# A change to a kernel

A Trainium2 kernel in Tile. Each change is traced through the code before it is run; then its result is given, and at the end why.

## The inputs

From the reference program:

~~~python
kernel_name = 'mk_adj_preln_d2_adj_512_122af1'
def setup_inputs(seed: int = 0):
    np.random.seed(seed)
    _w = jnp.asarray
    def _rec_inputs():
        import jax
        import jax.numpy as jnp
        _gk = jax.random.key(seed)
        x = -0.0002928 + 1 * jax.random.normal(jax.random.fold_in(_gk, 1), (3327, 512), jnp.float32)
        _a = jax.random.bernoulli(jax.random.fold_in(_gk, 2), 0.00480914, (3327, 3327))
        _a = jnp.logical_or(_a, jnp.swapaxes(_a, -1, -2))
        _a = jnp.logical_or(_a, jnp.eye(3327, dtype=bool))
        _af = _a.astype(jnp.float32)
        _af = _af * jax.random.uniform(jax.random.fold_in(_gk, 3), (3327, 3327), jnp.float32, 0.05, 5.41998)
        adj = _af
        return x, adj
    x, adj = _rec_inputs()
    def _L0_gnn_setup():
        import jax, jax.numpy as jnp
        import numpy as np
        N = 8192
        D = 512
        key = jax.random.key(seed)
        ks = jax.random.split(key, 6)
        s = 1.0 / np.sqrt(D)
        return {'x': jax.random.normal(ks[0], (N, D), jnp.float32), 'spatial_encoding': jax.random.normal(ks[1], (N, N), jnp.float32), 'edge_encoding': jax.random.normal(ks[2], (N, N), jnp.float32), 'Wq': jax.random.normal(ks[3], (D, D), jnp.float32) * s, 'bq': jnp.zeros((D,), jnp.float32), 'Wk': jax.random.normal(ks[4], (D, D), jnp.float32) * s, 'bk': jnp.zeros((D,), jnp.float32), 'Wv': jax.random.normal(ks[5], (D, D), jnp.float32) * s, 'bv': jnp.zeros((D,), jnp.float32)}
    _L0_gnn_all = _L0_gnn_setup()
    _L0_gnn_in = {k: v for k, v in _L0_gnn_all.items() if k in ('Wq', 'bq', 'Wk', 'bk', 'Wv', 'bv', )}
    del _L0_gnn_all
    def _L1_gnn_setup():
        import jax, jax.numpy as jnp
        import numpy as np
        N = 4096
        D_IN = 512
        D_OUT = 512
        key = jax.random.key(seed)
        k1, k2, k3 = jax.random.split(key, 3)
        X = jax.random.normal(k1, (N, D_IN), dtype=jnp.float32)
        A = jax.random.uniform(k2, (N, N), dtype=jnp.float32)
        W = jax.random.normal(k3, (D_OUT, D_IN), dtype=jnp.float32) * (1.0 / np.sqrt(D_IN))
        return {'X': X, 'A': A, 'W': W}
    _L1_gnn_all = _L1_gnn_setup()
    _L1_gnn_in = {k: v for k, v in _L1_gnn_all.items() if k in ('W', )}
    del _L1_gnn_all
    return {
        "x": x,
        "adj": adj,
        "L0_gnn_Wq": _L0_gnn_in["Wq"],
        "L0_gnn_bq": _L0_gnn_in["bq"],
        "L0_gnn_Wk": _L0_gnn_in["Wk"],
        "L0_gnn_bk": _L0_gnn_in["bk"],
        "L0_gnn_Wv": _L0_gnn_in["Wv"],
        "L0_gnn_bv": _L0_gnn_in["bv"],
        "L1_gnn_W": _L1_gnn_in["W"],
    }
~~~

## The kernel

This version passes the check below. Parts that the changes do not touch are left out, as marked.

~~~python
import itertools
import math
from contextlib import ExitStack, contextmanager
import concourse.bass as bass
import concourse.tile as tile
from concourse import mybir
from concourse.masks import make_identity
from concourse._compat import with_exitstack
F32 = mybir.dt.float32
AF = mybir.ActivationFunctionType
ALU = mybir.AluOpType
AX = mybir.AxisListType
P = 128
# ... lines 14 to 17 left out
ORDER = ("p5", "p1", "p6", "p7", "p2", "p3", "p4")
B_OF = {"p1": "B11", "p2": "B21", "p3": "B22", "p4": "T4", "p5": "T1", "p6": "T2", "p7": "T3"}
A_OF = {"p1": "A11", "p2": "A12", "p3": "S4", "p4": "A22", "p5": "S1", "p6": "S2", "p7": "S3"}
SUMS = ("S3", "S1", "S2", "S4")
HALF = 13
# ... lines 23 to 25 left out
H = tuple(n * P for n in HT)
Q = tuple(n * P // 2 for n in HT)
ROW = tuple(STRIPS[s] + y * HT[s] + k for y in range(2) for s in range(2) for k in range(HT[s]))
@with_exitstack
def graph_layers_kernel(
    ctx: ExitStack,
    tc: tile.TileContext,
    x: bass.AP,
    adjT: bass.AP,
    wq: bass.AP,
    wk: bass.AP,
    wvT: bass.AP,
    bq: bass.AP,
    bv: bass.AP,
    w1T: bass.AP,
    out: bass.AP,
    bad: bass.AP,
):
    nc = tc.nc
    N = out.shape[0]
    NP, D = x.shape
    DC = D // P
    NT = NP // P
    scale = 1.0 / math.sqrt(D)
    E = D // 2
    def pieces(n):
        m = n - n % 16
        return [(0, m), (m, n)] if m and m < n else [(0, n)]
    def store(dst, src, n, queue=nc.gpsimd):
        for a, z in pieces(n):
            queue.dma_start(dst[a:z], src[a:z])
    arena = ctx.enter_context(tc.tile_pool(name="arena", bufs=1))
    banks = ctx.enter_context(tc.tile_pool(name="banks", bufs=1, space=bass.MemoryType.PSUM))
    def large(k, shape, name):
        return arena.tile(shape, F32, name=name, tag=f"large{k}")
    def mid(k, shape, name):
        return arena.tile(shape, F32, name=name, tag=f"mid{k}")
    def half(k, shape, name):
        return arena.tile(shape, F32, name=name, tag=f"half{k}")
    def bank(k, name):
        return banks.tile([P, BW], F32, name=name, tag=f"bank{k}")
    def ring(*slots):
        turn = itertools.cycle(slots)
        def take(shape, name):
            kind, k = next(turn)
            return kind(k, shape, name)
        return take
    @contextmanager
    def in_order(*engines):
        traced = nc.cur_bb.bb.instructions
        before = traced[-1]
        yield
        begin = next(k for k in reversed(range(len(traced))) if traced[k] is before) + 1
        last = {}
        for ins in traced[begin:]:
            if ins.engine in engines:
                if ins.engine in last:
                    tc.add_manual_dep(ins, last[ins.engine].name,
                                      mybir.DependencyInfo(mybir.DependencyClass.NoSync, mybir.DependencyReason.DATA),
                                      reason="in_order")
                last[ins.engine] = ins
    const = ctx.enter_context(tc.tile_pool(name="const", bufs=1))
    dram = ctx.enter_context(tc.tile_pool(name="dram", bufs=1, space=bass.MemoryType.DRAM))
    small = ctx.enter_context(tc.tile_pool(name="small", bufs=4))
    ident = const.tile([P, P], F32, name="ident")
    make_identity(nc, ident)
    mhalf = const.tile([P, 1], F32, name="mhalf")
    nc.vector.memset(mhalf, -0.5)
    ones = const.tile([P, 1], F32, name="ones")
    nc.vector.memset(ones, 1.0)
    pad = const.tile([P, 1], F32, name="pad")
    nc.vector.memset(pad, 0.0)
    if N < NP:
        nc.gpsimd.affine_select(pad, pad, pattern=[[0, 1]], compare_op=ALU.is_gt, fill=-1000.0,
                                base=N - (NT - 1) * P, channel_multiplier=-1)
    padding = const.tile([P, 1], F32, name="padding")
    nc.vector.tensor_scalar(padding, pad, -1e-3, None, op0=ALU.mult)
    bq_sb = const.tile([P, DC], F32, name="bq_sb")
    tot = const.tile([P, NT], F32, name="tot")
    E_AT = {"A12": 0, "A22": 1, "A11": 2, "S1": 3, "S3": 4, "S2": 5, "S4": 6}
    qd = dram.tile([P, DC, NP], F32, name="qd")
    pd = [[dram.tile([P, len(E_AT), H[s]], F32, name=f"p{s}_{t}") for t in range(HALF)] for s in range(2)]
    sumd = [[dram.tile([P, len(SUMS), H[s]], F32, name=f"sum{s}_{t}") for t in range(HALF)] for s in range(2)]
    totd = dram.tile([1, NP], F32, name="totd")
    x1d = [dram.tile([P, D], F32, name=f"x1d{i}") for i in range(NT)]
# ... lines 111 to 119 stand in the diff
        yield nc.vector.tensor_add(b[5], b[3], b[4])
        yield nc.vector.tensor_sub(b[6], b[1], b[3])
        yield nc.vector.tensor_sub(b[7], b[2], b[5])
    def diagonal(a, r0, c0):
        lo, hi = max(r0, c0), min(r0 + P, c0 + a.shape[-1])
        return (slice(lo - c0, hi - c0), ident[:, lo - r0 : hi - r0]) if lo < hi else None
    def norm(src):
        st = small.tile([P, 6], F32, name="st")
        nc.vector.bn_stats(st, src)
        mv = small.tile([P, 2], F32, name="mv")
        nc.vector.bn_aggr(mv, st)
        ve = small.tile([P, 1], F32, name="ve")
        nc.vector.tensor_scalar(ve, mv[:, 1:2], EPS, None, op0=ALU.add)
        rstd = small.tile([P, 1], F32, name="rstd")
        nc.gpsimd.tensor_tensor(rstd, ve, mhalf, op=ALU.pow)
        def bias():
            nb = small.tile([P, 1], F32, name="nb")
            nc.vector.scalar_tensor_tensor(nb, mv[:, 0:1], -1.0, rstd, op0=ALU.mult, op1=ALU.mult)
            return nb
        return rstd, bias
    PACKS = ((0, 4), (4, 3), (7, 3), (10, 3))
    TURN = (1, 2, 0, 3)
    A = {"m1": 0, "p2": 1, "p4": 2, "p5": 3, "p6": 4, "p7": 5, "p3": 6}
    B = {"m1": 0, "p2": 2, "p3": 3, "p5": 4, "p6": 5, "p7": 6, "p4": 7}
    hp = [large(k, [P, 7, 2, n * P], f"hp{k}") for k, (_, n) in enumerate(PACKS)]
    def h_of(t, product, c):
        k = next(k for k, (a, n) in enumerate(PACKS) if a <= t < a + n)
        o = (t - PACKS[k][0]) * P
        return hp[k][:, A[product], c, o : o + P]
    def psum_ring(*ks):
        turn = itertools.cycle(ks)
        return lambda name: bank(next(turn), name)
    x_bank, y_bank, z_bank, tp_bank = psum_ring(0, 1), psum_ring(2, 3), psum_ring(4, 5), psum_ring(6, 7)
    class Chain:
        before = None
        def __init__(self, product, first, more, last):
            X, Y, Z = x_bank("X"), y_bank("Y"), z_bank("Z")
            product(Y, "m1", True)
            first(0, Y, -1)
            product(Z, "p5", True)
            first(3, Z, -1)
            product(X, "p2", True)
            more(0, X)
            product(Y, "p6", False)
            first(1, Y, -1)
            Chain.finish()
            product(Z, "p3", False)
            more(1, Z)
            product(Y, "p7", False)
            more(3, Y)
            def rest():
                product(Y, "p4", False)
                first(2, Y, 1)
                last()
            Chain.before = rest
        @staticmethod
        def finish():
            if Chain.before:
                Chain.before()
            Chain.before = None
    x_ring = ring(*((mid, k) for k in range(6, 15)), (half, 13), (half, 14))
    n_ring = ring(*((mid, k) for k in range(4)))
    def load_x(i, queue=nc.sync):
        xt = x_ring([P, D], "xt")
        queue.dma_start(xt, x[ROW[i] * P : (ROW[i] + 1) * P])
        return xt
    order = [(k, t + y * HALF) for k in TURN for t in range(PACKS[k][0], sum(PACKS[k])) for y in range(2)]
    def blocks(slots, name):
        return [b[:, k] for b in (half(j, [P, 2, 2, E], name) for j in slots) for k in range(2)]
    w_q, w_k = ([half(k, [P, 2, D], name) for k in slots] for name, slots in (("wq", (0, 1)), ("wk", (2, 3))))
    first = {}
    for c in range(DC):
        for w, src, queue in ((w_q, wq, nc.sync), (w_k, wk, nc.scalar)):
            queue.dma_start(w[c // 2][:, c % 2], src[c * P : (c + 1) * P])
        if c > 0:
            for (_, i), queue in zip(order[2 * c - 2 : 2 * c], (nc.sync, nc.scalar)):
                first[i] = load_x(i, queue)
    nc.sync.dma_start(bq_sb, bq)
    M = blocks(range(4, 8), "M")
    u = const.tile([P, DC], F32, name="u")
# ... lines 200 to 202 left out
    for _ in range(8):
# ... lines 204 to 209 left out
    for r in range(DC):
        for z in range(2):
            turned = -scale if r < 2 and z == 0 else scale
            nc.scalar.mul(M[2 * (r // 2) + z][:, r % 2], ps[r][:, z * E : (z + 1) * E], turned)
    nc.vector.scalar_tensor_tensor(M[4], M[0], -1.0, M[1], op0=ALU.mult, op1=ALU.subtract)
    for _ in four_differences(M, 1):
        pass
    def h_transposed(k):
        a, n = PACKS[k]
        for _, i in (o for o in order if o[0] == k):
            xt = first.pop(i) if i in first else load_x(i)
# ... lines 221 to 266 left out
    for k, then in itertools.zip_longest(TURN, TURN[1:]):
        if then is not None:
# ... lines 269 to 285 left out
    def more_queries(n, qt):
        wd = Q[groups[n][0]]
        qt += [half(k, [P, 2, Q[0]], "qt")[:, :, :wd] for k in q_slots[n % 2][4:]]
        for _ in four_differences(qt):
            yield
        nc.scalar.mul(qt[0], qt[0], -1.0)
        yield
# ... lines 293 to 300 left out
    class Pair:
# ... lines 302 to 306 left out
        def to(self, dst):
            return dst[self.s][self.t][:, :, self.c : self.c + self.wd]
        def sum_of_adjacency(self, m):
# ... lines 310 to 313 left out
            parts = ((0, 0), (0, 1)) if m == 0 else ((1, 1), (0, 1))
            nc.vector.tensor_add(o, *(g[k][:, y] for k, y in parts))
            for k, y in parts:
# ... lines 317 to 319 left out
            if m == 1:
                nc.gpsimd.dma_start(self.to(sumd)[:, 0:2], self.o)
        def multiply(self, qt):
# ... lines 323 to 328 left out
            def first(n, ps, sign):
                nc.vector.scalar_tensor_tensor(a[n], a[n], 2.0, ps[:, :wd], op0=ALU.mult,
                                               op1=ALU.add if sign > 0 else ALU.subtract)
                if n == 2:
                    nc.scalar.activation(g[1], g[1], AF.Exp, **({"bias": pad} if self.t == HALF - 1 else {}))
                    nc.gpsimd.dma_start(self.to(pd)[:, 0:2], g[1])
# ... lines 335 to 344 left out
        def s1(self):
            s1 = self.g[0][:, 1]
            nc.vector.tensor_add(s1, s1, self.g[1][:, 1])
            nc.gpsimd.dma_start(self.to(pd)[:, 2:4], self.g[0])
        def s2(self):
            nc.vector.tensor_add(self.e[:, 1], self.g[0][:, 0], self.g[0][:, 1])
            nc.gpsimd.dma_start(self.to(pd)[:, 4:6], self.e)
        def s4(self):
            self.last = fours[:, self.t % 2, : self.wd]
            nc.vector.tensor_add(self.last, self.e[:, 1], self.g[1][:, 0])
            nc.gpsimd.dma_start(self.to(pd)[:, 6], self.last)
# ... lines 356 to 363 left out
        def total(self, m, own=None):
            if self.t < HALF - 1:
                return
            acc, ps = Pair.acc, own or tp_bank("tot")
# ... lines 368 to 377 left out
    steps = [(n, t) for n in range(len(groups)) for t in range(HALF)]
    def fetch(k):
        if k < len(steps):
            pairs[k] = Pair(*steps[k])
    def beside_of(k):
        def on(j, what, *args):
            if 0 <= j < len(steps):
                getattr(pairs[j], what)(*args)
        def difference():
            if k < len(steps) and steps[k][1] >= 6:
# ... lines 388 to 398 left out
    for _ in more_queries(0, coming):
        pass
# ... lines 401 to 404 left out
    more_of = iter(())
    with in_order(*(e.engine for e in (nc.vector, nc.tensor, nc.gpsimd, nc.sync))):
        for k, (n, t) in enumerate(steps):
# ... lines 408 to 415 left out
        k = len(steps)
        beside = beside_of(k)
        for what in beside[:2]:
            what()
        Chain.finish()
        for what in (*beside[5:], *beside_of(k + 1)[:2]):
            what()
# ... lines 423 to 426 left out
    steps_of_scores = steps
    ROLE = {"p1": 0, "p6": 2, "p7": 4, "p5": 6, "p2": 7, "p3": 1, "p4": 5, "p8": 3}
    def seven():
        return {r: bank(ROLE[r], r) for r in ("p6", "p7", "p5", "p2", "p3", "p4", "p1")}
    verdict = []
    def judge():
# ... lines 433 to 447 left out
        verdict.append(ps)
    def judged():
        ps, one = verdict[0], small.tile([1, 4], F32, name="one")
        nc.vector.reduce_sum(one[:, 0:1], ps[:1, :NT], axis=AX.X)
        nc.vector.tensor_reduce(one[:, 1:2], ps[:1, P : 2 * P], axis=AX.X, op=ALU.max)
        nc.vector.tensor_reduce(one[:, 2:3], ps[:1, 2 * P : 3 * P], axis=AX.X, op=ALU.min)
        nc.vector.scalar_tensor_tensor(one[:, 3:4], one[:, 2:3], RATIO, one[:, 1:2], op0=ALU.mult, op1=ALU.is_ge)
        nc.vector.scalar_tensor_tensor(one[:, 3:4], one[:, 0:1], NT * P - 0.5, one[:, 3:4], op0=ALU.is_ge, op1=ALU.mult)
        nc.vector.tensor_scalar(bad, one[:, 3:4], 0.5, None, op0=ALU.is_lt)
# ... lines 457 to 467 left out
    def prepare():
        wv_w1.append(weights(wvT))
        bvs.append(half(11, [P, D], "bv_sb"))
        nc.sync.dma_start(bvs[0], bass.AP(tensor=bv.tensor, offset=bv.offset, ap=[[0, P], [1, D]]))
        LD = adjT.shape[1]
# ... lines 473 to 481 left out
    def other_weights():
        b11, b21, b22, t1, t2, t3 = blocks((11, 12, 13), "w1")
        b12, t4 = (mid(k, [P, 2, E], "w1") for k in (10, 11))
        W.extend((b11, b12, b21, b22, t1, t2, t3, t4))
        for z in range(2):
            for y in range(2):
                block = w1T[z * E : (z + 1) * E, y * E : (y + 1) * E]
                nc.sync.dma_start(W[2 * z + y], block.rearrange("(c p) e -> p c e", p=P))
        differences.append(four_differences(W))
    def difference():
        next(differences[0])
    def turn_sign():
        nc.scalar.mul(W[0], W[0], -1.0)
    nsd = const.tile([P, NT], F32, name="nsd")
    parts = {}
    def view(k, j):
        if k not in parts:
            n = PACKS[k][1]
            parts[k] = large(k, [P, n, 4, Q[0]], f"part{k}")
        return parts[k][:, j]
    def turns(*views):
        turn = itertools.cycle(views)
        return lambda: view(*next(turn))
    a_ring = turns((0, 0), (0, 1), (0, 2), (0, 3), (1, 0))
    o_ring3 = turns((1, 1), (1, 2), (2, 0))
    b_ring = ring(*((half, k) for k in (0, 1, 2, 3, 8, 9, 10)))
    r_ring = ring(*((half, k) for k in (4, 5, 6, 7)))
    cts = {}
    def set_up():
        free = [view(k, j)[:, 2 * m : 2 * m + 2] for k, j in ((2, 2), (3, 0), (3, 1), (3, 2)) for m in range(2)]
        free = [f.rearrange("p a w -> p (a w)") for f in free] + [mid(k, [P, H[0]], f"ct{k}") for k in range(10)]
        for s in range(2):
            cts[s] = [[free.pop()[:, : H[s]] for d in range(DC)] for y in range(2)]
        cts["to"] = [free.pop() for k in range(2)]
    spare = [(mid, k) for k in range(10, 15)]
    job_ring = ring(*spare[2:], (half, 14))
    x_slots = [lambda k=k: view(2, 1).rearrange("p a w -> p (a w)")[:, k * D : (k + 1) * D] for k in range(3)]
    x_slots = itertools.cycle([*x_slots, lambda: mid(10, [P, D], "xt")])
    h_ring = ring((mid, 11))
    ts_slots = [lambda k=k: view(2, 1).rearrange("p a w -> p (a w)")[:, k * D : (k + 1) * D] for k in range(3)]
    ts_slots = itertools.cycle([*ts_slots, *(lambda k=k: mid(k, [P, D], "ts") for k in range(12, 15))])
    xr_ring = ring(*spare[:3], (half, 14))
    out_ring = ring((half, 12), (half, 13), *spare[3:])
    xr_last = ring(*((half, k) for k in (4, 5, 6)))
    out_last = ring((half, 12), (half, 13), *spare[2:], (half, 14))
    def left(g, s, what, t):
        js = [HALF - 1] if t is None else [t, t + PAIRS]
        a = a_ring().rearrange("p a w -> p (a w)")[:, : len(js) * H[s]].rearrange("p (k w) -> p k w", k=len(js))
        diagonals = []
        for k, j in enumerate(js):
            if g == 0:
                nc.sync.dma_start(a[:, k], pd[s][j][:, E_AT[what], :])
                continue
            if what in SUMS:
                nc.sync.dma_start(a[:, k], sumd[s][j][:, SUMS.index(what), :])
                continue
            y, z = int(what[1]) - 1, int(what[2]) - 1
            r0, c0 = ROW[z * HALF + j] * P, STRIPS[s] * P + y * H[s]
            nc.sync.dma_start(a[:, k], adjT[r0 : r0 + P, c0 : c0 + H[s]])
            d = diagonal(a[:, k], r0, c0)
            if d:
                diagonals.append((a[:, k, d[0]], d[1]))
        return a.rearrange("p k (y w) -> p k y w", y=2), diagonals
    class Right:
        def __init__(self, g, r, t):
            self.g, self.r = g, r
            self.its = (HALF - 1,) if t is None else (t, t + PAIRS)
            self.n = len(self.its)
            self.t2 = t2d[g][PAIRS if t is None else t]
        def rows(self, dst, h, z):
            for k, i in enumerate(self.its):
                src = rowd[self.g][ROW[h * HALF + i]]
                nc.sync.dma_start(dst[:, k], src if z is None else src[:, z * E : (z + 1) * E])
        def load(self):
            n, r = self.n, self.r
            self.b = b_ring([P, 8, P], "b")
            self.own = self.b[:, 0 : 2 * n].rearrange("p (k z) e -> p k (z e)", k=n)
            if r in ("p5", "p6"):
                self.two = r_ring([P, 2, D], "rows")[:, :n]
                self.rows(self.two, 0, None)
            if r in ("p7", "p4"):
                self.one = r_ring([P, 2, E], "rows")[:, :n]
                if r == "p7":
                    self.rows(self.one, 1, 1)
                else:
                    nc.sync.dma_start(self.one, self.t2[:, 0 : 2 * n].rearrange("p (k z) e -> p k (z e)", k=n))
            if r != "p5":
                self.rows(self.own, *{"p1": (0, 0), "p6": (1, 1), "p7": (0, 1), "p2": (1, 0), "p3": (1, 1), "p4": (1, 0)}[r])
# ... lines 570 to 585 stand in the diff
        def load(self):
# ... lines 587 to 597 stand in the diff
                for k, (y, z) in enumerate(((0, 0), (0, 1), (1, 0), (1, 1))):
                    yield nc.tensor.matmul(ps[("p2", "p3", "p4", "p8")[k]][:, :w], b[:, z], a[:, 0, y],
                                           start=k == 3, stop=True)
                return
            o, first = self.o, [("p1", 0, a[:, 0, 0])]
            seven = [("p6", 5, o[:, 2]), ("p7", 6, o[:, 0]), ("p5", 4, o[:, 1]),
                     ("p2", 2, a[:, 1, 0]), ("p3", 3, o[:, 3]), ("p4", 7, a[:, 1, 1])]
            for r, i, m in seven + first if self.t == 0 else first + seven:
                yield nc.tensor.matmul(ps[r][:, :w], b[:, i], m, start=self.t == 0,
                                       stop=self.t == PAIRS - 1 and r in ("p1", "p5", "p6", "p7"))
    flags = []
    class Gather:
        def __init__(self, r, s, last):
            ct, hw, qw = cts[s], H[s], Q[s]
            def region(y, z):
                return [ct[y][2 * z + k] for k in range(2)]
            self.r, self.last, self.place = r, last, {"p5": (1, 1), "p1": (0, 0)}.get(r)
            self.to = region(*self.place) if self.place else [cts["to"][k][:, :hw] for k in range(2)]
            self.width = qw
            self.spots = ((0, slice(0, qw)), (1, slice(0, qw)), (0, slice(qw, hw)), (1, slice(qw, hw)))
            self.regions = [region(y, z) for y in range(2) for z in range(2)]
        def parts(self, of):
            return [of[k][:, w] for k, w in self.spots]
        def first(self, ps):
            p = {k: ps[k][:, : self.width] for k in ("p1", "p6", "p7", "p5")}
            c11, c12, c21, c22 = self.parts(self.to)
            nc.scalar.copy(c11, p["p1"])
            nc.vector.tensor_sub(c22, p["p6"], c11)
            nc.vector.tensor_add(c21, c22, p["p7"])
            nc.vector.tensor_sub(c12, c22, p["p5"])
            nc.vector.tensor_sub(c22, c21, p["p5"])
            if self.last:
                for o, c, op in zip(self.parts(self.regions[2]), (c11, c12, c21, c22), (ALU.add, ALU.subtract, ALU.add, ALU.add)):
                    nc.vector.tensor_tensor(o, o, c, op=op)
        def rest(self, ps):
            p = {k: ps[k][:, : self.width] for k in ("p2", "p3", "p4", "p8")}
            if self.last:
                flags.append(nc.values_load(bad, min_val=0, max_val=1))
                for o, k in zip(self.parts(self.regions[2]), p):
                    nc.vector.tensor_add(o, o, p[k])
                return
            c11, c12, c21, c22 = self.parts(self.to)
            nc.vector.tensor_add(c11, c11, p["p2"])
            nc.vector.tensor_sub(c12, p["p3"], c12)
            nc.vector.tensor_add(c21, c21, p["p4"])
            nc.vector.tensor_add(c22, c22, p["p8"])
        def settle(self):
# ... lines 645 to 658 stand in the diff
    class Job:
        def __init__(self, k, s, j):
            self.k, self.s, self.j = k, s, j
        def load(self):
            s, j, w = self.s, self.j, H[self.s]
            self.a, self.b = (job_ring([P, H[0]], "job")[:, :w] for _ in range(2))
            r0, c0 = ROW[self.k * HALF + j] * P, STRIPS[s] * P
            nc.sync.dma_start(self.a, sumd[s][j][:, 1 + self.k])
            nc.sync.dma_start(self.b, adjT[r0 : r0 + P, c0 : c0 + w])
            self.d = diagonal(self.b, r0, c0)
        def make(self):
            nc.vector.tensor_add(self.a, self.a, self.b)
            if self.d:
                nc.vector.tensor_add(self.a[:, self.d[0]], self.a[:, self.d[0]], self.d[1])
            nc.gpsimd.dma_start(sumd[self.s][self.j][:, 2 + self.k], self.a)
    def times_weights(i, w):
        s, y, k = where(i)
        ps = bank(ROLE["p8"], "p8")
        for d in range(DC):
            nc.tensor.matmul(ps, cts[s][y][d][:, k * P : (k + 1) * P], w[d], start=d == 0, stop=d == DC - 1)
        return ps
    xts = {}
    def attend_load(i):
        xts[i] = next(x_slots)()
        nc.scalar.dma_start(xts[i], x[i * P : (i + 1) * P])
    def attend(i):
        xt, ps = xts[i], times_weights(i, wv_w1[0])
        nc.vector.scalar_tensor_tensor(xt, ps, rs[:, i : i + 1], xt, op0=ALU.mult, op1=ALU.add)
        nc.vector.tensor_add(xt, xt, bvs[0])
        nc.gpsimd.dma_start(x1d[i], xt)
        normed[i] = norm(xt)
    def attended(i):
        h1 = h_ring([P, D], "h1")
        nc.scalar.activation(h1, xts[i], AF.Relu, bias=normed[i][1](), scale=normed[i][0])
        nc.gpsimd.dma_start(rowd[1][i], h1)
    normed = {}
    PARTS = (("p2", 1, True, 0, 1), ("m1", 0, True, 0, -1), ("p5", 1, False, 3, -1), ("p6", 0, False, 1, -1),
             ("p3", 1, False, 1, 1), ("p7", 0, False, 3, 1), ("p4", 0, False, 2, 1))
    AFTER = ((0, 0), (0, 2), (0, 4), (0, 6), (1, 1), (1, 3), (1, 5))
# ... lines 698 to 712 stand in the diff
                self.ps = bank(ROLE["p8"], "pw").rearrange("p (k e) -> p k e", k=2)
# ... lines 714 to 720 stand in the diff
            if name in ("p2", "p5", "p6", "p4"):
                nc.scalar.mul(to, ps, by)
            else:
                nc.vector.scalar_tensor_tensor(to, ps, by, to, op0=ALU.mult, op1=ALU.add)
            if j == len(PARTS) - 1:
                for i, ts in zip(self.its, self.to):
                    nc.gpsimd.dma_start(rowd[2][i], ts)
    xrs = {}
    def finish_load(i, z=(0, 1)):
        c0, c1 = z[0] * E, (z[-1] + 1) * E
        xrs[i] = xr_ring([P, D], "xr")
        nc.scalar.dma_start(xrs[i][:, c0:c1], x1d[i][:, c0:c1])
    def last_load(i):
        xr = xr_last([P, 2, E], "xr")
        for k in range(2):
            xrs[i + k] = xr[:, k]
            nc.scalar.dma_start(xr[:, k], x1d[i + k][:, 0:E])
    def finish(i, z=(0, 1), spot=None, queue=nc.gpsimd):
        s, y, k = where(i)
        n = min(P, N - i * P)
        c0, c1 = z[0] * E, (z[-1] + 1) * E
        xr = xrs[i]
        pt = bank(ROLE["p8"] if spot is None else spot, "pt")
        for d in range(c0 // P, c1 // P):
            nc.tensor.transpose(pt[:, d * P : (d + 1) * P], cts[s][y][d][:, k * P : (k + 1) * P], ident)
        o = (out_ring if spot is None else out_last)([P, D], "r")
        nc.scalar.activation(o[:, c0:c1], pt[:, c0:c1], AF.Relu, scale=sd[:, i : i + 1])
        nc.vector.tensor_add(o[:, c0:c1], o[:, c0:c1], xr[:, c0:c1])
        store(out[i * P : i * P + n, c0:c1], o[:n, c0:c1], n, queue)
    every = (*range(PAIRS), None)
    rights = {(g, r, t): Right(g, r, t) for g in range(3) for r in ORDER for t in every}
    steps = [Step(g, r, s, t, rights[g, r, t]) for g in range(3) for r in ORDER for s in range(2) for t in every]
# ... lines 753 to 759 stand in the diff
    for g in range(3):
        for n, r in enumerate(ORDER):
            for t, e in enumerate(every):
                k = number_of(g, n, 0, t)
                rh = rights[g, r, e]
                for what, when in ((rh.load, k - 5), (rh.make, k - 3)):
                    if when < 0:
                        early.append(what)
                    else:
                        at(when, what)
    jobs = [Job(k, s, j) for k in range(2) for s in range(2) for j in range(HALF)]
    k0, k1 = number_of(0, 0, 1, 0), number_of(1, 5, 0, 0) - 4
    for n, job in enumerate(jobs):
        k = k0 + n * (k1 - k0) // len(jobs)
        at(k, job.load)
        at(k + 2, job.make)
    def rows(g, k, i, *z):
        if g == 0:
            at(k - 2, attend_load, i)
            at(k, attend, i)
            at(k + 1, attended, i)
        else:
            at(k - 1, finish_load, i, *z)
            at(k, finish, i, *z)
    k = number_of(0, 5, 1, 2)
    for i in ROW:
        if steps[k].t is None:
# ... lines 787 to 799 stand in the diff
    within = {}
    for (n, s, t), its in {
        (5, 1, 2): (0,), (5, 1, 3): (1,), (5, 1, 4): (2,), (5, 1, 5): (3,),
        (6, 0, 0): (4,), (6, 0, 1): (5,), (6, 0, 2): (6, 17), (6, 0, 3): (14, 18), (6, 0, 4): (15, 19), (6, 0, 5): (16,),
        (6, 1, 2): (7, 8), (6, 1, 3): (9, 10), (6, 1, 4): (11, 12), (6, 1, 5): (None, 13),
    }.items():
        for i, when in zip(its, (between, within)):
            if i is not None:
                k = number_of(2, n, s, t)
                at(k - 1, finish_load, i)
                when.setdefault(k, []).append((finish, (i,)))
    for t, i in enumerate(range(20, NT)):
        rows(2, number_of(2, 4, 0, t), i, (1,))
    for n, i in enumerate(range(20, NT, 2)):
        at(number_of(2, 6, 1, 2) + n, last_load, i)
    for k, what in ((1, totals), (2, prepare), (6, prepared), (8, judge), (9, judged)):
        at(k, what)
    k = number_of(1, 4, 0, 0)
    at(k, other_weights)
    for n in range(4):
        at(k + 3 + n, difference)
    at(k + 8, turn_sign)
# ... lines 822 to 831 stand in the diff
            steps[k + 3].load()
        if step.t == 0:
            banks_of.update(seven())
        if not cts:
# ... lines 836 to 846 stand in the diff
            if j == 4 and t == PAIRS - 1 and gatherer.last:
# ... lines 848 to 867 stand in the diff
        for n, i in enumerate(range(20, NT)):
            finish(i, (0,), (0, 2, 4, 6, 7, 1)[n], (nc.gpsimd, nc.sync)[n % 2])
    return flags[0]
@with_exitstack
def general_kernel(
    ctx: ExitStack,
    tc: tile.TileContext,
    x: bass.AP,
    adj: bass.AP,
    adjT: bass.AP,
    wq: bass.AP,
    wk: bass.AP,
    wvT: bass.AP,
    bq: bass.AP,
    bv: bass.AP,
    w1T: bass.AP,
    out: bass.AP,
):
    nc = tc.nc
    N, D = x.shape
    DC = D // P
    NT = (N + P - 1) // P
    NB = (N + BW - 1) // BW
    TB = BW // P
    scale = 1.0 / math.sqrt(D)
    def rows(i):
        return min(P, N - i * P)
    def width(b):
        return min(BW, N - b * BW)
    def tiles_of(b):
        return range(b * TB, min(NT, (b + 1) * TB))
    def pieces(n):
        m = n - n % 16
        return [(0, m), (m, n)] if m and m < n else [(0, n)]
    def load(dst, src, n):
        for a, z in pieces(n):
            nc.sync.dma_start(dst[a:z], src[a:z])
    def store(dst, src, n):
        for a, z in pieces(n):
            nc.gpsimd.dma_start(dst[a:z], src[a:z])
    const = ctx.enter_context(tc.tile_pool(name="const", bufs=1))
    held = ctx.enter_context(tc.tile_pool(name="held", bufs=1))
    work = ctx.enter_context(tc.tile_pool(name="work", bufs=2))
    psum = ctx.enter_context(tc.tile_pool(name="psum", bufs=2, space=bass.MemoryType.PSUM))
    dram = ctx.enter_context(tc.tile_pool(name="dram", bufs=1, space=bass.MemoryType.DRAM))
    ident = const.tile([P, P], F32, name="ident")
    make_identity(nc, ident)
    mhalf = const.tile([P, 1], F32, name="mhalf")
    nc.vector.memset(mhalf, -0.5)
    bq_sb = const.tile([P, DC], F32, name="bq_sb")
    nc.sync.dma_start(bq_sb, bq)
    qh = [held.tile([P, DC, TB * P if b < NB - 1 else len(tiles_of(b)) * P], F32, name=f"qh{b}")
          for b in range(NB)]
    def h1(i):
        b, t = divmod(i, TB)
        return qh[b][: rows(i), :, t * P : (t + 1) * P]
    x1d = [dram.tile([rows(i), D], F32, name=f"x1d{i}") for i in range(NT)]
    def layernorm(dst, src, n):
        st = work.tile([P, 6], F32, name="st")
        nc.vector.bn_stats(st[:n], src)
        mv = work.tile([P, 2], F32, name="mv")
        nc.vector.bn_aggr(mv[:n], st[:n])
        ve = work.tile([P, 1], F32, name="ve")
        nc.vector.tensor_scalar(ve[:n], mv[:n, 1:2], EPS, None, op0=ALU.add)
        rstd = work.tile([P, 1], F32, name="rstd")
        nc.gpsimd.tensor_tensor(rstd[:n], ve[:n], mhalf[:n], op=ALU.pow)
        nc.vector.tensor_scalar(dst, src, mv[:n, 0:1], rstd[:n], op0=ALU.subtract, op1=ALU.mult)
    with tc.tile_pool(name="kv", bufs=1) as kv:
        hT = [kv.tile([P, DC, width(b)], F32, name=f"hT{b}") for b in range(NB)]
        v = [kv.tile([P, D], F32, name=f"v{i}") for i in range(NT)]
        with tc.tile_pool(name="proj", bufs=1) as proj:
            def load_x(i):
                xt = proj.tile([P, D], F32, name="xt", bufs=4)
                load(xt, x[i * P : i * P + rows(i)], rows(i))
                return xt
            first = [load_x(i) for i in tiles_of(0)]
            w = {}
            def weight(nm, src, tag):
                w[nm] = proj.tile([P, DC, D], F32, name=f"w{nm}", tag=tag)
                nc.sync.dma_start(w[nm], src.rearrange("(c p) o -> p c o", p=P))
# ... lines 948 to 1000 left out
        S = {}
        def scores(i):
# ... lines 1003 to 1006 left out
            for c in range(NB):
                wd = width(c)
                s = sp.tile([P, BW], F32, name="s")
                load(s[:n, :wd], adj[i * P : i * P + n, c * BW : c * BW + wd], n)
                ch.append(s)
            xt = work.tile([P, D], F32, name="xr")
            load(xt[:n], x[i * P : i * P + n], n)
# ... lines 1014 to 1023 left out
            sums = work.tile([P, NB], F32, name="sums")
            for c in range(NB):
                wd = width(c)
                nc.scalar.activation(ch[c][:n, :wd], ch[c][:n, :wd], AF.Exp, bias=nmx[:n],
                                     accum_out=sums[:n, c : c + 1])
            tot = work.tile([P, 1], F32, name="tot")
            nc.vector.reduce_sum(tot[:n], sums[:n], axis=AX.X)
# ... lines 1031 to 1047 left out
        def attend(i):
            n = rows(i)
            _, xt, rs = S[i]
# ... lines 1051 to 1071 left out
    with tc.tile_pool(name="conv", bufs=1) as conv:
# ... lines 1073 to 1077 left out
        def chunk(j, b, diagonal):
            m, wd = rows(j), width(b)
            a = conv.tile([P, BW], F32, name="a", bufs=12)
            load(a[:m, :wd], adjT[j * P : j * P + m, b * BW : b * BW + wd], m)
# ... lines 1082 to 1099 left out
        waiting = None
        for b in range(NB):
            wd = width(b)
            acc = [psum.tile([P, BW], F32, name="mm", bufs=4) for _ in range(DC)]
            for j in range(NT):
# ... lines 1105 to 1109 left out
                if j == 1 and waiting:
                    temp(*waiting)
# ... lines 1112 to 1115 left out
            waiting = b, axt
        for b in range(NB):
            its = tiles_of(b)
            acc = [psum.tile([P, D], F32, name="mm", bufs=4) for _ in its]
            res = []
            for i in its:
                xr = conv.tile([P, D], F32, name="x1", bufs=8)
                load(xr, x1d[i], rows(i))
                res.append(xr)
            for j in range(NT):
                m = rows(j)
                a = chunk(j, b, False)
                for t, i in enumerate(its):
# ... lines 1129 to 1131 left out
                if j == 1 and waiting:
                    temp(*waiting)
                    waiting = None
            for t, i in enumerate(its):
# ... lines 1136 to 1140 left out
def kernel(x, adj, L0_gnn_Wq, L0_gnn_bq, L0_gnn_Wk, L0_gnn_bk, L0_gnn_Wv, L0_gnn_bv, L1_gnn_W):
    import numpy as np
    import concourse.bacc as bacc
    from concourse.bass_utils import run_bass_kernel_spmd
    def plain(a):
        return np.ascontiguousarray(np.asarray(a))
    def padded(a):
        a = np.asarray(a)
        n = -(-a.shape[0] // P) * P
        t = np.zeros((n, a.shape[1] if a.shape[1] % P == 0 else n), a.dtype)
        t[: a.shape[0], : a.shape[1]] = a
# ... lines 1152 to 1168 left out
    args, arrays = [], {}
    for name, a in ins.items():
        arrays[f"in_{name}_dram"] = a
        args.append(nc.dram_tensor(f"in_{name}_dram", a.shape, mybir.dt.from_np(a.dtype), kind="ExternalInput").ap())
    out = nc.dram_tensor("out_dram", x.shape, F32, kind="ExternalOutput").ap()
    with tile.TileContext(nc) as tc:
        with tc.tile_pool(name="flag", bufs=1) as flag:
            bad = flag.tile([1, 1], mybir.dt.int32, name="bad")
            x_in, adj_in, *rest = args
            with tc.If(graph_layers_kernel(tc, x_in, *rest, out, bad) > 0):
                general_kernel(tc, x_in[: x.shape[0]], adj_in, *rest, out)
    r = run_bass_kernel_spmd(nc, [arrays], core_ids=[0])
    return r.results[0]["out_dram"]
~~~

## The check

Each version is built for the chip and then run in the instruction-level simulator with its race detector on. The run must end, and the outputs must be finite and agree with the reference within bounds. A version can fail by a data race, a semaphore race, a deadlock, NaN or inf, wrong values, a read of memory that it has not written, or a refusal by the build. The simulator fills memory that was never written with NaN and refuses most reads of bytes that still belong to an earlier tile. Tile gives a tile its slot at its first write; tiles of one tag take their slots in the order in which the code first writes them, while other ready work may be reordered; a deadlock over slots is found when the kernel is built. The race detector takes semaphore waits and drains, with what follows from them, as order. Queue order serves between TensorE's matmuls and transposes, except in the row-tile case below; on another engine it does not order a compute instruction's write after an earlier compute instruction's read, whatever the distance. It also counts as data races, when nothing orders them, two engines on one PSUM bank and 32-partition quadrant, reads included; two matmuls from different row tiles of one tiling mode into one bank and quadrant; and two Pool instructions in which different Q7 cores both read or both write the same 16 partitions, the cores being counted from each operand's start partition. A wait on an engine's compute instruction covers its earlier compute instructions. Most reads of SBUF or PSUM bytes last written under another tensor's name are refused, padding included.

## Change 1, to the kernel above

~~~diff
--- before.py
+++ after.py
@@ -111,9 +111,9 @@
     rowd = [[dram.tile([P, D], F32, name=f"row{g}_{i}") for i in range(NT)] for g in range(3)]
     t2d = [[dram.tile([P, 4, P], F32, name=f"t2{g}_{t}") for t in range(PAIRS + 1)] for g in range(3)]
     def four_sums(o, g):
-        nc.vector.tensor_add(o[:, 0:2], g[:, 0:4:3], g[:, 1:2].to_broadcast([P, 2, g.shape[-1]]))
-        nc.vector.tensor_add(o[:, 2], o[:, 1], g[:, 0])
-        nc.vector.tensor_add(o[:, 3], o[:, 2], g[:, 2])
+        yield nc.vector.tensor_add(o[:, 0:2], g[:, 0:4:3], g[:, 1:2].to_broadcast([P, 2, g.shape[-1]]))
+        yield nc.vector.tensor_add(o[:, 2], o[:, 1], g[:, 0])
+        yield nc.vector.tensor_add(o[:, 3], o[:, 2], g[:, 2])
     def four_differences(b, first=0):
         if first == 0:
             yield nc.vector.tensor_sub(b[4], b[0], b[1])
@@ -570,16 +570,15 @@
         def make(self):
             own, r = self.own, self.r
             if r == "p5":
-                nc.vector.tensor_sub(own, self.two[:, :, 0:E], self.two[:, :, E:D])
+                yield nc.vector.tensor_sub(own, self.two[:, :, 0:E], self.two[:, :, E:D])
             if r == "p6":
-                nc.vector.tensor_add(own, own, self.two[:, :, 0:E])
-                nc.vector.tensor_sub(own, own, self.two[:, :, E:D])
+                yield nc.vector.tensor_add(own, own, self.two[:, :, 0:E])
+                yield nc.vector.tensor_sub(own, own, self.two[:, :, E:D])
                 nc.gpsimd.dma_start(self.t2[:, 0 : 2 * self.n], self.b[:, 0 : 2 * self.n])
             if r in ("p7", "p4"):
-                nc.vector.tensor_sub(own, own, self.one)
+                yield nc.vector.tensor_sub(own, own, self.one)
             if self.n == 2:
-                for _ in four_differences([self.b[:, k] for k in range(8)]):
-                    pass
+                yield from four_differences([self.b[:, k] for k in range(8)])
     class Step:
         def __init__(self, g, r, s, t, right):
             self.g, self.r, self.s, self.t, self.right = g, r, s, t, right
@@ -587,11 +586,11 @@
             self.a, self.diagonals = left(self.g, self.s, A_OF[self.r], self.t)
         def sums(self):
             for a, d in self.diagonals:
-                nc.vector.tensor_add(a, a, d)
+                yield nc.vector.tensor_add(a, a, d)
             if self.t is None:
                 return
             self.o = o_ring3()[:, :, : Q[self.s]]
-            four_sums(self.o, self.a.rearrange("p k y w -> p (k y) w"))
+            yield from four_sums(self.o, self.a.rearrange("p k y w -> p (k y) w"))
         def multiply(self, ps):
             a, b, w = self.a, self.right.b, Q[self.s]
             if self.t is None:
@@ -645,14 +644,14 @@
             r11, r12, r21, r22 = self.regions
             for k, to in enumerate(self.to):
                 if self.r == "p6":
-                    nc.vector.tensor_sub(r12[k], to, r11[k])
+                    yield nc.vector.tensor_sub(r12[k], to, r11[k])
                 elif self.r == "p7":
-                    nc.vector.tensor_add(r21[k], to, r12[k])
-                    nc.vector.tensor_sub(r12[k], r22[k], r12[k])
-                    nc.vector.tensor_sub(r22[k], r21[k], r22[k])
+                    yield nc.vector.tensor_add(r21[k], to, r12[k])
+                    yield nc.vector.tensor_sub(r12[k], r22[k], r12[k])
+                    yield nc.vector.tensor_sub(r22[k], r21[k], r22[k])
                 elif not self.place and not self.last:
                     t = {"p2": r11, "p3": r12, "p4": r21}[self.r]
-                    nc.vector.tensor_add(t[k], t[k], to)
+                    yield nc.vector.tensor_add(t[k], t[k], to)
     def where(i):
         s = int(i >= STRIPS[1])
         return (s, *divmod(i - STRIPS[s], HT[s]))
@@ -698,15 +697,15 @@
     class Temp:
         def __init__(self, *its):
             self.its = its
+        def blocks(self):
+            return [[cts[s][y][2 * z + c][:, k * P : (k + 1) * P] for c in range(2)]
+                    for s, y, k in map(where, self.its) for z in range(2)]
         def sums(self):
-            a11, a12, a21, a22 = self.blocks = [
-                [cts[s][y][2 * z + c][:, k * P : (k + 1) * P] for c in range(2)]
-                for s, y, k in map(where, self.its) for z in range(2)
-            ]
+            a11, a12, a21, a22 = self.blocks()
             self.o = half(14, [P, 4, 2, P], "rows")
             for k, x, y in ((1, a21, a22), (2, None, a11), (3, None, a12), (0, a11, a21)):
                 for c in range(2):
-                    nc.vector.tensor_add(self.o[:, k, c], self.o[:, {2: 1, 3: 2}[k], c] if x is None else x[c], y[c])
+                    yield nc.vector.tensor_add(self.o[:, k, c], self.o[:, {2: 1, 3: 2}[k], c] if x is None else x[c], y[c])
         def product(self, j):
             name, h, new, n, sign = PARTS[j]
             if j == 0:
@@ -714,7 +713,7 @@
                 self.to = [next(ts_slots)() for _ in self.its]
             left, ps = {"m1": 0, "p2": 1, "p4": 3}.get(name), self.ps[:, h]
             for c in range(2):
-                a = self.o[:, {"p7": 0, "p5": 1, "p6": 2, "p3": 3}[name], c] if left is None else self.blocks[left][c]
+                a = self.o[:, {"p7": 0, "p5": 1, "p6": 2, "p3": 3}[name], c] if left is None else self.blocks()[left][c]
                 nc.tensor.matmul(ps, a, W[B[name]][:, c], start=new and c == 0, stop=c == 1, skip_group_check=True)
             i = self.its[n // 2]
             to, by = self.to[n // 2][:, n % 2 * E : (n % 2 + 1) * E], (sd if sign > 0 else nsd)[:, i : i + 1]
@@ -753,7 +752,6 @@
     between = {}
     def number_of(g, r, s, t):
         return ((g * len(ORDER) + r) * 2 + s) * len(every) + t
-    last_of = {}
     def at(k, what, *args):
         between.setdefault(k, []).append((what, args))
     early = []
@@ -787,13 +785,13 @@
             k += 1
         rows(0, k, i)
         k += 1
-    inserted = {}
+    inserted, sums_of = {}, {}
     k = number_of(1, 5, 1, 2)
     for n in range(0, NT, 2):
         if steps[k].t is None:
             k += 1
         w = Temp(*ROW[n : n + 2])
-        last_of[k - 1] = w.sums
+        sums_of[k] = w.sums
         for j, (later, m) in enumerate(AFTER):
             inserted.setdefault((k + later, m), []).append((w, j))
         k += 2
@@ -822,10 +820,23 @@
     for k in range(3):
         steps[k].load()
     for what in early:
-        what()
+        for _ in what() or ():
+            pass
     for k in range(2):
-        steps[k].sums()
+        for _ in steps[k].sums():
+            pass
     banks_of, gathers = {}, {}
+    waiting = []
+    def flow(tasks):
+        for what, args in tasks:
+            yield from what(*args) or (None,)
+    def first_of(parts):
+        while parts:
+            yield from parts[0]
+            parts.pop(0)
+    def do(part, n=None):
+        for _ in itertools.islice(part, n):
+            pass
     def run(k):
         step = steps[k]
         if k + 3 < len(steps):
@@ -836,11 +847,16 @@
             set_up()
         if step.t is None:
             banks_of["p8"] = bank(ROLE["p1"], "p8")
-        t, sums = step.t, steps[k + 2].sums if k + 2 < len(steps) else tuple
+        t = step.t
+        for what, args in between.get(k, ()):
+            if "load" in what.__name__:
+                what(*args)
         if t == PAIRS - 1:
             gathers[step.r, step.s] = Gather(step.r, step.s, k == len(steps) - 2)
         gatherer = gathers.get((step.r, step.s))
         weighs = any((k, j) in inserted for j in range(7))
+        if k in sums_of and not waiting:
+            do(sums_of.pop(k)())
         for j, _ in enumerate(itertools.chain((None,), step.multiply(banks_of))):
             for w, n in inserted.get((k, j), ()):
                 w.product(n)
@@ -848,20 +864,27 @@
                 gatherer.first(banks_of)
             for what, args in within.get(k, ()) if j == 4 else ():
                 what(*args)
-            if weighs and j == 2:
-                sums()
+            if j == 2 and k in sums_of:
+                sums = sums_of.pop(k)()
+                do(sums, 4)
+                waiting.insert(1, sums)
+            elif weighs and j > 0:
+                do(first_of(waiting), 2)
         if t is None:
+            do(first_of(waiting))
             gatherer.rest(banks_of)
-        if not weighs:
-            sums()
+        added = 2 + (t is None)
+        waiting.append(steps[k + 2].sums() if k + 2 < len(steps) else iter(()))
         if t == PAIRS - 1 and not gatherer.last:
+            do(first_of(waiting))
             gatherer.first(banks_of)
         if t is None:
-            gatherer.settle()
-        for what, args in between.get(k, ()):
-            what(*args)
-        if k in last_of:
-            last_of[k]()
+            waiting.append(gatherer.settle())
+        waiting.append(flow([(what, args) for what, args in between.get(k, ()) if "load" not in what.__name__]))
+        if (k + 1, 0) not in inserted and (k + 1, 1) not in inserted:
+            do(first_of(waiting))
+        while len(waiting) > added:
+            do(waiting.pop(0))
     with in_order(*(e.engine for e in (nc.vector, nc.tensor, nc.gpsimd, nc.scalar, nc.sync))):
         for k in range(len(steps)):
             run(k)
~~~

### Trace

1. The hunks, in order:
   - `four_sums` becomes a generator of three adds into `o[:, 0:2]`, `o[:, 2]`, `o[:, 3]`.
   - `Right.make` becomes a generator over the `b` tile (blocks 0 to 7), with the p6 store to `t2` inside it.
   - `Step.sums` becomes a generator (diagonal adds, then an `o_ring3` view).
   - `Gather.settle` becomes a generator over the `cts` regions.
   - `Temp.blocks` becomes a method, and `Temp.sums` a generator of eight adds into a `half14` tile.
   - `last_of` is dropped; `sums_of[k]` holds the Temp sums under the product's own step.
   - The early calls are drained explicitly; `waiting`, `flow`, `first_of`, `do` are new.
   - `run` moves loads to the front and spreads the Vector adds between the matmuls. `in_order` is not changed.

2. Do all callers of the new generators drain them? `for _ in what() or (): pass` and `for _ in steps[k].sums(): pass` do so before the first run. `flow` has `yield from what(*args) or (None,)`, which serves plain functions that return None and generators alike. Callers of `four_sums` in lines left out cannot be seen; no finding is placed there.

3. Does `"load" in what.__name__` split correctly? `rh.load`, `job.load`, `attend_load`, `finish_load` and `last_load` go first; `make`, `attend`, `finish`, `totals`, `prepare` and `judge` go to `flow`. A load at k-5 stays ahead of its make at k-3, so this closes.

4. Ordinary trips, where `weighs` is false. At run 0, `waiting` is empty; `steps[2].sums()` and a `flow` are appended; `(1, 0)` and `(1, 1)` are not in `inserted`, so `do(first_of(waiting))` runs with n=None. The `islice` then has no limit, `first_of` reaches its end, each part is exhausted and popped. `steps[2].sums()` is traced before `multiply` of step 2 and after its load. A reused `o_ring3` slot was last read by an earlier step's traced matmuls, and Tile tracks that order. These trips are sound.

5. The first weighing trip. `k = number_of(1, 5, 1, 2)`; call it K. The 26 blocks in halves of 13 (`HALF = 13`, with `(t, t + PAIRS)` and a lone 12) give PAIRS = 6, so `every` has seven entries. The first Temp is `sums_of[K]`, with products at (K,0), (K,2), (K,4), (K,6), (K+1,1), (K+1,3), (K+1,5).
   At the end of run K-1, `(K, 0)` is in `inserted`, so the drain is skipped. `waiting` is `[steps[K+1].sums(), flow]`, length 2, equal to `added`. Run K therefore starts with both parts waiting, and `if k in sums_of and not waiting` is false.

6. Run K by j:
   - j=0: product 0 (p2) reads block 1 of `self.blocks()`, legal before any sum.
   - j=1: `elif weighs and j > 0: do(first_of(waiting), 2)`. Step K+1 has r = `ORDER[5]` = "p3", `A_OF` gives S4, which is in `SUMS`, so there are no diagonals; its generator has three yields. Two are taken: `o[:, 0:2]` and `o[:, 2]`.

7. What happens to the third add? `first_of` is suspended inside `yield from parts[0]`. The only references to that `first_of` object are the argument of `do` and the `islice`; both go when `do` returns. Python then closes the abandoned generator, and closing one that is suspended in `yield from` closes the inner generator as well. So `parts[0]`, the step's own `sums()`, is closed. `parts.pop(0)` is not reached, so the dead generator stays at the front. At the next call it yields nothing and is popped. `o[:, 3]` of step K+1 is never traced.
   Its `multiply` reads `("p3", 3, o[:, 3])`. That view is in a persistent `part` tile and holds step K-2's sums (t=0, same s and width), so this alone gives finite wrong numbers.

8. Does the direct call escape this? At j=2, `sums = sums_of.pop(k)()` is held by the local name and `do(sums, 4)` slices it directly, so it survives. Four adds are traced: k=1 and k=2, that is `o[:, 1]` and `o[:, 2]` with both c. Products 2 (p5, index 1, at j=4) and 3 (p6, index 2, at j=6) have their operands. Then `waiting.insert(1, sums)` gives `[closed sums, Temp sums, flow]`.

9. j=3: `do(first_of(waiting), 2)` again. The closed part yields nothing and is popped. `yield from` enters the Temp sums and takes two items, `o[:, 3]` with c=0 and c=1. The slice ends, `first_of` is discarded, and the Temp sums are closed. The loop order is `((1, ...), (2, ...), (3, ...), (0, a11, a21))`, so both adds of `o[:, 0]` are lost.

10. Is `o[:, 0]` read, and what does it hold? At (K+1, 3), product 5 is `("p7", 0, False, 3, 1)` and takes `self.o[:, {"p7": 0, ...}[name], c]`, that is `o[:, 0, c]`, as a matmul's stationary operand. The tile is `half(14, [P, 4, 2, P], "rows")`, created anew for each Temp under tag `half14`. That tag served other tiles before: `x_ring`'s `xt` and `job_ring`'s `job`. Nothing printed writes `o[:, 0]` of this tile, and its first writes cover only blocks 1, 2 and 3. The bytes read still belong to an earlier tile's name, or were never written. The check refuses such a read.

11. Other losses of the same kind. From j=4 the `flow` is entered, two items are taken, and it is closed, so tails of `Right.make` vanish. For r="p4" the yields are one subtraction and four differences; with two taken, `b[5]` to `b[7]` of a fresh `b_ring` tile stay unwritten although `multiply` reads index 5, 6 and 7. Those are refusals of the same kind, near in time. A `settle` left waiting at a t=None step loses its later adds too, with wrong `cts` values.

12. Could the build stop first? Every affected tile has some write, so it has a slot; the missing instructions are reads' producers, not waits. No new cycle of slots is visible, and the PSUM banks named are the same ones. Dropped adds create no unordered pair, since Tile derives order from the accesses that are traced.

13. Weighing: the stale `o[:, 3]` would only show at the final comparison, while `o[:, 0]` of the first Temp, or a truncated `b` tile, is refused as soon as a matmul reads it. This follows from the tracing code and so holds on every schedule. The forecast is a refused read of bytes not written under the tile's name.

Verdict before the run: it reads memory that it has not written, or goes out of bounds (chance of passing: 4 in 100).

### Result

The version read memory that it had not written, or went out of bounds.

~~~text
RuntimeError: Attempt to read data for sbuf tensor rows_7830 (id: 911) accessed memory that's potentially conflicting with
  - job_7528 (line 64, id: 901)
~~~

## Trying a fix

Steps 7, 9 and 10 found this fault. The refused `rows_7830` is the `half(14, [P, 4, 2, P], "rows")` tile of `Temp.sums`, and `job_7528` is the earlier `job_ring` tile under `half14`, whose bytes stayed unwritten where closing the generator lost the `o[:, 0]` adds.

~~~diff
--- before.py
+++ after.py
@@ -833,5 +833,6 @@
     def first_of(parts):
         while parts:
-            yield from parts[0]
+            for made in parts[0]:
+                yield made
             parts.pop(0)
     def do(part, n=None):
~~~

A `for` loop does not close the generator it walks, and `waiting` still holds it, so the next call resumes it. In step K the third add of `Step.sums` comes at j=3 and the eighth Temp add at j=5, before products 4 and 5 at (K+1, 1) and (K+1, 3). `Right.make` and `settle` also finish before their readers. The risk is an order or slot conflict under `in_order` among adds that had been lost; none is visible in the printed lines. Chance of passing: 88 in 100.

The patched version passed the check.

The pass confirms that a loop which leaves the waiting generator open cures the fault: the lost adds are traced again at their places between the matmuls, and nothing of the change is given up or further ordered. The forecast's worry about slots under `in_order` did not come true. The mend of `Right.make` and of the step's `o[:, 3]` was not tested apart from it, and the patched version was not run on a chip.

## Why change 1 failed

The deciding rule is Python's: a generator dropped while suspended in `yield from` passes the close on to the inner one, while a `for` loop leaves an inner generator that something else still holds open. Before the change, plain functions traced all their adds in one call. A chip would be harmed too: by the code, the adds are absent from the program, and p7 would multiply old job data (not run).

The trace in hindsight. Steps 7, 9 and 10 decided it and hold.

Recounted: PAIRS 6 and seven entries agree with `HALF = 13`. The Temp yields 8 adds, of which 4 and then 2 are taken. The make of "p4" yields 5, and the sums of step K+1 yield 3.

The truncated `b` tile of step 11 and the stale `o[:, 3]` of step 7 share the mechanism and are removed by the same lines, but the failing run stopped at "rows" and shows neither. Step 2 set callers of `four_sums` in left-out lines aside; the pass of the patched version leaves no failure there in the simulator.

Step 11 is false about `settle`. Those left waiting before a weighing step are those of "p3" and "p4", which yield two adds each, and that of "p5", which yields none. One `do(first_of(waiting), 2)` takes both adds before the close, so no `cts` add is lost. Its "From j=4" is wrong as well: the `flow` waiting in run K holds no tasks, and the first truncated `make`, that of "p4", is entered at j=1 of run K+3. Neither point touches the verdict.

To carry over. When straight-line tracing code becomes generators advanced a few items at a time, check whether any wrapper that uses `yield from` is dropped half way, since closing it closes the inner generator and the remaining instructions are never emitted.
